# A change to a kernel

A Trainium2 kernel in raw Bass. Each change is traced through the code before it is run; then its result is given, and at the end why.

## The inputs

From the reference program:

~~~python
kernel_name = 'mk_adj_resnorm_d1_adj_r2_cad4e9'
_drawn_inputs = setup_inputs
def setup_inputs(seed: int=0):
    np.random.seed(seed)
    _w = jnp.asarray
    def _rec_inputs():
        import jax
        import jax.numpy as jnp
        _gk = jax.random.key(seed)
        x = -0.0002928 + 1 * jax.random.normal(jax.random.fold_in(_gk, 1), (4096, 256), jnp.float32)
        _a = jax.random.bernoulli(jax.random.fold_in(_gk, 2), 0.000488281, (4096, 4096))
        _af = _a.astype(jnp.float32)
        adj = _af
        return (x, adj)
    x, adj = _rec_inputs()
    def _L0_gnn_setup():
        import jax, jax.numpy as jnp
        import numpy as np
        SIZE_U = 2048
        SIZE_V = 2048
        N = SIZE_U + SIZE_V
        C_IN = 256
        C_OUT = 256
        EDGE_P = 0.005
        LEAKY_SLOPE = 0.01
        def _xavier_uniform(key, shape):
            fan_in, fan_out = shape
            lim = float(np.sqrt(6.0 / (fan_in + fan_out)))
            return jax.random.uniform(key, shape, jnp.float32, minval=-lim, maxval=lim)
        key = jax.random.key(seed)
        k1, k2, k3, k4 = jax.random.split(key, 4)
        x = jax.random.normal(k1, (N, C_IN), jnp.float32)
        adj = (jax.random.uniform(k2, (N, N)) < EDGE_P).astype(jnp.float32)
        weightr = _xavier_uniform(k3, (C_IN, C_OUT))
        weightd = _xavier_uniform(k4, (C_IN, C_OUT))
        bias = jnp.zeros((C_OUT,), jnp.float32)
        return {'x': x, 'adj': adj, 'weightr': weightr, 'weightd': weightd, 'bias': bias}
    _L0_gnn_all = _L0_gnn_setup()
    _L0_gnn_in = {k: v for k, v in _L0_gnn_all.items() if k in ('weightr', 'weightd', 'bias')}
    del _L0_gnn_all
    return {'x': x, 'adj': adj, 'L0_gnn_weightr': _L0_gnn_in['weightr'], 'L0_gnn_weightd': _L0_gnn_in['weightd'], 'L0_gnn_bias': _L0_gnn_in['bias']}
def setup_inputs(seed=0):
    import zlib
    import numpy as np
    out = dict(_drawn_inputs(seed))
    spreads = {'L0_gnn_bias': (0.0, 0.1)}
    factors = {}
    for name, (base, spread) in spreads.items():
        noise = np.random.default_rng([zlib.crc32(name.encode()), seed]).standard_normal(out[name].shape)
        drawn = base * np.exp(spread * noise) if base else spread * noise
        out[name] = jnp.asarray(drawn.astype(out[name].dtype))
    for name, factor in factors.items():
        out[name] = (out[name] * factor).astype(out[name].dtype)
    return out
~~~

## The kernel

This version passes the check below. Parts that the changes do not touch are left out, as marked.

~~~python
import concourse.bass as bass
from concourse import mybir
from contextlib import ExitStack
N = 4096
C = 256
P = 128
TILES = N // P
HALF = TILES // 2
KC = C // P
GROUP = 4
GROUPS = TILES // GROUP
SLOPE = 0.01
EPS = 1e-5
WIDTHS = (1280, 1408, 1408)
NS = len(WIDTHS)
STARTS = tuple(sum(WIDTHS[:s]) for s in range(NS))
K = 8
KS = K + 1
PAY = K + 2
ROW = N + NS * K
BATCH = 4
BATCHES = TILES // BATCH
BP = BATCH * NS
RAW = 3
CAP = 4
LIST_LAG = 6
# ... lines 27 to 38 stand in the diff
    todo = {R: [0, 1] for R in range(0, TILES, 2)}
    order, visits = [], []
    for t in range(TILES):
        now, seen = [], []
        for R, left in todo.items():
            near = [s for s in left if t >= max(table_at[s], lists_at[R])]
            if near == [0] and lists_at[R] >= table_at[1]:
                near = []
            if near and len(now) + 2 * len(near) <= CAP:
                now += [(R + v, s) for v in range(2) for s in near]
                seen += [(R + v, tuple(near)) for v in range(2)]
                todo[R] = [s for s in left if s not in near]
        order.append(now)
        visits.append(seen)
    full = [R + v for R, left in todo.items() if left for v in range(2)]
    rest = [R for R in range(TILES) if R not in full]
    ends = rest + full
    first = [(R, s) for R in full for s in todo[R // 2 * 2]]
    late = first[:2] + [(R, NS - 1) for R in rest] + first[2:] + [(R, NS - 1) for R in full]
    lasts = {R: (*todo[R // 2 * 2], NS - 1) for R in ends}
    return order, late, visits, ends, lasts
def sparse_path(nc, ctx, x, adj, wr, wd, bias, out, flag):
    f32 = mybir.dt.float32
    f16 = mybir.dt.float16
    bf16 = mybir.dt.bfloat16
    u32 = mybir.dt.uint32
    ALU = mybir.AluOpType
    ACT = mybir.ActivationFunctionType
    AX = mybir.AxisListType
    def sb(name, shape, dt=f32):
        return ctx.enter_context(nc.sbuf_tensor("s_" + name, shape, dt))
    def sem(name):
        return ctx.enter_context(nc.semaphore("s_" + name))
    GATHERS, LATE, VISITS, ENDS, LASTS = make_plan()
    N_EARLY = sum(map(len, VISITS))
    def visits_of(t):
        return VISITS[t] if 0 <= t < TILES else []
    stage_segs = [visit for now in VISITS for visit in now] + [(R, LASTS[R]) for R in ENDS]
    earlier = [max((m for m in range(k) if stage_segs[m][0] == R), default=-1) for k, (R, _) in enumerate(stage_segs)]
    stage_of = {(R, s): k for k, (R, segs) in enumerate(stage_segs) for s in segs}
    ringed = [g for now in GATHERS + [LATE] for g in now]
    place = {g: n for n, g in enumerate(ringed)}
    built = [(R, s) for R, segs in stage_segs for s in segs]
# ... lines 82 to 87 stand in the diff
    acc = sb("acc", [P, TILES, C])
    ring = sb("ring", [P, RING, C])
    spread = sb("spread", [P, S_RING, P])
    junk = sb("junk", [P, ROW], bf16)
    x_early = sb("x_early", [P, 2, BATCH, C])
    x_cols = sb("x_cols", [P, 2, 2 * KC, P])
    weights = sb("weights", [P, 2, KC, C])
    bias_rows = sb("bias_rows", [P, C])
    ident = sb("ident", [P, P])
    ones = sb("ones", [P, P])
    before = sb("before", [P, P], f16)
    minus_next = sb("minus_next", [P, P], f16)
    lane_cells = sb("lane_cells", [P, P, BP], f16)
# ... lines 101 to 107 stand in the diff
    valid = sb("valid", [P, BP, K], f16)
    pay = sb("pay", [P, BP, PAY + 1], f16)
    steps = sb("steps", [P, BP, PAY + 1], f16)
    reach = sb("reach", [P, P, BP], f16)
    mask = sb("mask", [P, BP, KS])
    kk = sb("kk", [P, BP])
    count = sb("count", [P, TILES * NS], f16)
    start = sb("start", [P, TILES * NS], f16)
# ... lines 116 to 121 stand in the diff
    marks = sb("marks", [P, 4])
    stats = sb("stats", [P, Z_PAIRS, 24])
# ... lines 124 to 129 stand in the diff
    starts_ps = list_bank[:, 0:BP]
    steps_cols = list_bank[:, 64:64 + BP * (PAY + 1)]
    lane_cols = list_bank[:, 256:256 + BP * (PAY + 1)].rearrange("p (b k) -> p b k", k=PAY + 1)
    raw_ld = [[sem(f"raw_ld{b}{s}") for s in range(NS)] for b in range(RAW)]
# ... lines 134 to 143 stand in the diff
    reach_ok, steps_ok, lane_ps, lane_ok = sem("reach_ok"), sem("steps_ok"), sem("lane_ps"), sem("lane_ok")
    ring_ld = [sem(f"ring_ld{k}") for k in range(RING)]
    spread_ok, y_ps, acc_ok, u_ok = sem("spread_ok"), sem("y_ps"), sem("acc_ok"), sem("u_ok")
    root_ok, diag_ok = sem("root_ok"), sem("diag_ok")
    var_ok, rstd_ok, shift_ok, y_ok = sem("var_ok"), sem("rstd_ok"), sem("shift_ok"), sem("y_ok")
    stored = [sem(f"stored{k}") for k in range(Z_PAIRS)]
# ... lines 150 to 156 stand in the diff
        return raw[:, b, first * C:(first + m) * C]
    def y_pair(k):
        return y_banks[(N_EARLY + 2 * k) % Y_BUFS // 2][:, :]
    def y_ps_of(k):
        return y_banks[k % Y_BUFS // 2][:, k % 2 * C:(k % 2 + 1) * C]
    def stat(k, n, m=1):
        return stats[:, k % Z_PAIRS, n:n + m]
    def stat_group(q, n, m):
        ks = GROUPS_END[q]
        first = ks[0] % Z_PAIRS
        return stats[:, first:first + len(ks), n:n + m]
    def z_pair(k, v=0, m=2):
        first = (2 * (k % Z_PAIRS) + v) * C
        return raw[:, 1, first:first + m * C]
    def seg_cols(t, s, more=0):
        first = STARTS[s] + s * K
        return raw[:, t % RAW, first:first + WIDTHS[s] + more]
    def rows_of(R, s):
        n = place[R, s]
        return ring[:, n % RING, :], ring_ld[n % RING], 16 * (n // RING + 1)
    def cells_of(j):
        return slice(j * BP, (j + 1) * BP)
# ... lines 179 to 185 stand in the diff
            def load_x(g):
                sp.dma_start(x_early[:, g % 2], x_v[:, g * BATCH:(g + 1) * BATCH, :]).then_inc(x_ld[g % 2], 16)
            def load_w(s, w):
                sp.dma_start(weights[:, s], w.rearrange("(k p) n -> p k n", p=P)).then_inc(w_ld[s], 16)
            load_x(0)
            for t in range(TILES):
                if t >= RAW:
                    sp.wait_ge(sum_ok, t - RAW + 1)
                    sp.wait_ge(find_ok, t - RAW + 1)
                for s in range(NS):
                    sp.dma_start(seg_cols(t, s), adj[t * P:(t + 1) * P, STARTS[s]:STARTS[s] + WIDTHS[s]]).then_inc(
                        raw_ld[t % RAW][s], 16)
                if t == 0:
                    load_w(0, wr)
                if t == 2:
                    load_w(1, wd)
                    sp.wait_ge(consts, N_CONSTS)
                    for s in range(NS):
                        sp.dma_start(tables[s][WIDTHS[s]:WIDTHS[s] + 1, :], zeros[:, :]).then_inc(zero_st, 16)
                    sp.dma_start(bias_rows[:, :], bias.partition_broadcast(P)).then_inc(bias_ld, 16)
                g = t // BATCH + 1
                if t % BATCH == 0 and g < BATCHES:
# ... lines 208 to 229 stand in the diff
        def _(act):
            def turn_out(m):
                act.wait_ge(xT_ps, m + 1)
                if m >= 2:
                    act.wait_ge(h_ps, m - 1)
                nc.scalar.copy(x_cols[:, m % 2].rearrange("p k r -> p (k r)"), xT_bank[:, :]).then_inc(xT_ok, 1)
            def scale_rows(m):
                act.wait_ge(pow_ok, m + 1)
                act.wait_ge(h_ps, m + 1)
                for v in range(2):
                    t = 2 * m + v
                    nc.scalar.activation(acc[:, t, :], h_banks[m % 2][:, v * C:(v + 1) * C], ACT.Copy,
                                         scale=dinv[:, t:t + 1]).then_inc(g_ok, 1)
            def store_rows(m):
                act.wait_ge(g_ok, 2 * m + 2)
                for t in (2 * m, 2 * m + 1):
                    act.dma_start(table_rows(t), acc[:, t, :]).then_inc(row_st[m], 16)
# ... lines 247 to 253 stand in the diff
                        act.wait_ge(sum_ok, t)
                    nc.scalar.activation(junk[:, :], raw[:, t % RAW, :], ACT.Abs,
                                         accum_out=sums[:, t:t + 1]).then_inc(sum_ok, 1)
                m = t // 2
                if t % 2 == 0 and 1 <= m <= TILES // 2:
                    scale_rows(m - 1)
                if t % 2 == 1 and m + 1 < TILES // 2:
                    turn_out(m + 1)
                if t % 2 == 0 and 1 <= m <= TILES // 2:
                    store_rows(m - 1)
                for R, _ in visits_of(t - 3):
                    act.wait_ge(y_ps, stage // 2 * 2 + 2)
                    act.wait_ge(row_st[R // 2], 32)
# ... lines 267 to 273 stand in the diff
                    act.wait_ge(stored[k % Z_PAIRS], 16 * (k // Z_PAIRS))
                nc.scalar.copy(z_pair(k), y_pair(k)).then_inc(u_ok, 1)
            def normal(k):
                act.wait_ge(shift_ok, group_of[k] + 1)
                for v in range(2):
# ... lines 279 to 289 stand in the diff
                g = 2 * m // BATCH
                pe.wait_ge(x_ld[g % 2], 16 * (g // 2 + 1))
                if m >= 1:
                    pe.wait_ge(xT_ok, m)
                for v in range(2):
                    for k in range(KC):
                        i = nc.tensor.transpose(xT_bank[:, (v * KC + k) * P:(v * KC + k + 1) * P],
                                                x_early[:, g % 2, 2 * m % BATCH + v, k * P:(k + 1) * P], ident[:, :])
                i.then_inc(xT_ps, 1)
            def make_rows(m):
                side = m // (HALF // 2)
                pe.wait_ge(w_ld[side], 16)
                pe.wait_ge(xT_ok, m + 1)
                if m >= 2:
                    pe.wait_ge(g_ok, 2 * m - 2)
                for v in range(2):
                    for k in range(KC):
                        i = nc.tensor.matmul(h_banks[m % 2][:, v * C:(v + 1) * C], x_cols[:, m % 2, v * KC + k, :],
                                             weights[:, side, k, :], start=(k == 0), stop=(k == KC - 1))
                i.then_inc(h_ps, 1)
            def starts_batch(j):
                pe.wait_ge(count_ok, j + 1)
                if j >= 1:
                    pe.wait_ge(lane_ok, j)
                nc.tensor.matmul(starts_ps, before[:, :], count[:, cells_of(j)],
                                 start=True, stop=True).then_inc(start_ps, 1)
            def steps_batch(j):
                pe.wait_ge(pay_ok, j + 1)
                nc.tensor.matmul(steps_cols, minus_next[:, :], pay[:, :, :].rearrange("p b k -> p (b k)"),
                                 start=True, stop=True).then_inc(steps_ps, 1)
            def lanes_batch(j):
                pe.wait_ge(reach_ok, j + 1)
                pe.wait_ge(steps_ok, j + 1)
                for b in range(BP):
                    i = nc.tensor.matmul(lane_cols[:, b, :], reach[:, :, b], steps[:, b, :], start=True, stop=True)
                i.then_inc(lane_ps, 1)
            def add_rows(k):
                R, segs = stage_segs[k]
                if k >= Y_BUFS and k % 2 == 0:
                    if k - Y_BUFS < N_EARLY:
                        pe.wait_ge(acc_ok, k - Y_BUFS + 2)
                    else:
                        pe.wait_ge(u_ok, (k - Y_BUFS - N_EARLY) // 2 + 1)
                if k == 0:
                    pe.wait_ge(bias_ld, 16)
                if earlier[k] >= 0:
                    pe.wait_ge(acc_ok, earlier[k] + 1)
                else:
# ... lines 338 to 344 stand in the diff
                for s in segs:
                    rows, landed, value = rows_of(R, s)
                    pe.wait_ge(landed, value)
                    i = nc.tensor.matmul(y_ps_of(k), spread[:, built_at[R, s] % S_RING, :], rows,
                                         start=False, stop=s == segs[-1], skip_group_check=True)
                i.then_inc(y_ps, 1)
            pe.wait_ge(consts, N_CONSTS)
            turn_x(0)
            stage = 0
            for t in range(TILES + AFTER):
                j = t // BATCH - 1
                if t % BATCH == 1 and 0 <= j < BATCHES:
                    lanes_batch(j)
                if t % 2 == 0 and t < TILES:
                    make_rows(t // 2)
                if t % BATCH == 0 and 0 <= j < BATCHES:
                    starts_batch(j)
                if t % 2 == 0 and t + 2 < TILES:
                    turn_x(t // 2 + 1)
                if t % BATCH == 0 and 0 <= j < BATCHES:
                    steps_batch(j)
                for _ in visits_of(t - 2):
                    add_rows(stage)
# ... lines 368 to 370 left out
            while stage < len(stage_segs):
                add_rows(stage)
                stage += 1
        @block.gpsimd
        def _(pool):
            nc.gpsimd.memset(ident[:, :], 0.0).then_inc(consts, 1)
            nc.gpsimd.memset(before[:, :], 1.0).then_inc(consts, 1)
            nc.gpsimd.memset(minus_next[:, :], 0.0).then_inc(consts, 1)
            for s in range(NS):
                first = STARTS[s] + s * K + WIDTHS[s]
                i = nc.gpsimd.memset(raw[:, :, first:first + K], 1.0)
# ... lines 382 to 389 left out
            nc.gpsimd.memset(half_neg[:, :], -0.5).then_inc(consts, 1)
            pool.wait_ge(consts, 9)
            nc.gpsimd.affine_select(out=ident[:, :], in_=ident[:, :], compare_op=ALU.not_equal, fill=1.0, base=0,
# ... lines 393 to 403 left out
            tables_seen = 0
            def gather(R, s):
                nonlocal lists_seen, tables_seen
                if R // BATCH + 1 > lists_seen:
                    lists_seen = R // BATCH + 1
                    pool.wait_ge(lane_ok, lists_seen)
                if tables_seen == 0:
                    pool.wait_ge(zero_st, 16 * NS)
                pairs = (STARTS[s] + WIDTHS[s] + P) // (2 * P)
                for m in range(tables_seen, pairs):
                    pool.wait_ge(row_st[m], 32)
                tables_seen = max(tables_seen, pairs)
                rows, landed, _ = rows_of(R, s)
                if place[R, s] >= RING:
                    pool.wait_ge(y_ps, stage_of[ringed[place[R, s] - RING]] + 1)
                nc.gpsimd.indirect_dma_start(
                    rows, None, tables[s],
                    bass.IndirectOffsetOnAxis(ap=lane_idx[:, R * NS + s:R * NS + s + 1], axis=0)).then_inc(landed, 16)
            def make_diag(k):
                n = first_no[k]
                R = stage_segs[k][0]
                pool.wait_ge(root_ok, R // 2 + 1)
                if n >= DIAGS:
# ... lines 427 to 452 stand in the diff
                nc.gpsimd.tensor_tensor(stat_group(q, 18, 2), stat_group(q, 16, 2),
                                        half_neg[:, 0:2 * m].rearrange("p (k v) -> p k v", v=2),
# ... lines 455 to 466 stand in the diff
                finish(ended)
                ended += 1
        @block.vector
        def _(dve):
            links = [0]
            def then(i):
                links[0] += 1
                i.then_inc(link, 1)
                dve.wait_ge(link, links[0])
            nc.vector.memset(ones[:, :], 1.0)
            for s in range(NS):
                nc.vector.memset(widths[:, :, s], float(WIDTHS[s]))
                i = nc.vector.memset(pay[:, s::NS, K:K + 1], float(WIDTHS[s]))
            then(i)
            dve.wait_ge(consts, N_CONSTS)
            then(nc.vector.tensor_scalar(pay[:, :, K + 2], own_lane[:, :].broadcast_to([P, BP]), 1.0, None, ALU.mult))
            def find(t, s):
                dve.wait_ge(raw_ld[t % RAW][s], 16 * (t // RAW + 1))
                return nc.vector.max_index(found[:, t // BATCH % 2, t % BATCH, s, :], ones[:, 0:K], seg_cols(t, s, K))
            def count_batch(j):
                if j >= 1:
                    dve.wait_ge(steps_ps, j)
                    dve.wait_ge(start_ps, j)
                cells = found[:, j % 2].rearrange("p b s k -> p (b s) k")
                limit = widths[:, :, :].rearrange("p b s -> p (b s)").unsqueeze(2).broadcast_to([P, BP, K])
                nc.vector.tensor_tensor(valid[:, :, :], cells, limit, ALU.is_lt)
                then(nc.vector.tensor_tensor(pay[:, :, 0:K], cells, limit, ALU.min))
                with nc.allow_low_precision("counts up to 8"):
                    nc.vector.tensor_reduce(count[:, cells_of(j)], valid[:, :, :], AX.X, ALU.add).then_inc(count_ok, 1)
            def starts_of(j):
                dve.wait_ge(start_ps, j + 1)
                then(nc.vector.tensor_copy(start[:, cells_of(j)], starts_ps))
                nc.vector.tensor_scalar(pay[:, :, K + 1], start[:, cells_of(j)], -1.0, None, ALU.mult).then_inc(pay_ok, 1)
# ... lines 500 to 508 left out
            def lanes_of(j):
                dve.wait_ge(lane_ps, j + 1)
                nc.vector.tensor_copy(lane_row[:, cells_of(j)], lane_cols[:, :, K + 2])
                then(nc.vector.tensor_scalar(kk[:, :], lane_cols[:, :, K + 1], own_lane[:, :], float(K),
                                             ALU.add, ALU.min))
                then(nc.vector.tensor_tensor(mask[:, :, :], slots[:, :].unsqueeze(1).broadcast_to([P, BP, KS]),
                                             kk[:, :].unsqueeze(2).broadcast_to([P, BP, KS]), ALU.is_equal))
                then(nc.vector.tensor_tensor(mask[:, :, :], mask[:, :, :], lane_cols[:, :, 0:KS], ALU.mult))
                with nc.allow_low_precision("whole numbers up to 1408"):
                    nc.vector.tensor_reduce(lane_idx[:, cells_of(j)], mask[:, :, :], AX.X, ALU.add).then_inc(lane_ok, 1)
            n_built = 0
            def build(k):
                nonlocal n_built
                R, segs = stage_segs[k]
                dve.wait_ge(lane_ok, R // BATCH + 1)
                for s in segs:
                    if n_built >= S_RING:
                        dve.wait_ge(y_ps, stage_of[built[n_built - S_RING]] + 1)
                    nc.vector.tensor_scalar(spread[:, n_built % S_RING, :], lanes32[:, :],
                                            lane_row[:, R * NS + s:R * NS + s + 1], None,
                                            ALU.is_equal).then_inc(spread_ok, 1)
                    n_built += 1
            stage = 0
            for t in range(TILES + 1):
                j = t // BATCH - 1
                for s in range(NS):
                    if t < TILES:
                        i = find(t, s)
                        if s == NS - 1:
                            i.then_inc(find_ok, 1)
                    if t % BATCH == 0 and 0 <= j < BATCHES and s == 0:
                        starts_of(j)
                        reach_of(j)
                    if t % BATCH == 0 and 0 <= j < BATCHES and s == 1:
                        steps_of(j)
                    if t % BATCH == 1 and 0 <= j < BATCHES and s == 1:
                        lanes_of(j)
                for _ in visits_of(t - 1):
                    build(stage)
                    stage += 1
                if t % BATCH == BATCH - 1:
                    dve.wait_ge(find_ok, t + 1)
                    count_batch(t // BATCH)
            dve.wait_ge(count_ok, BATCHES)
# ... lines 553 to 560 stand in the diff
            then(nc.vector.tensor_tensor(checks[:, :], start[:, :], count[:, :], ALU.add))
            then(nc.vector.tensor_reduce(marks[:, 1:2], checks[:, :], AX.X, ALU.max))
            then(nc.vector.tensor_scalar(marks[:, 1:2], marks[:, 1:2], float(P), None, ALU.is_gt))
            then(nc.vector.tensor_scalar(marks[:, 0:1], marks[:, 0:1], 1.0, None, ALU.is_lt))
            dve.wait_ge(lane_ok, BATCHES)
            nc.vector.tensor_tensor(marks[:, 2:3], marks[:, 0:1], marks[:, 1:2], ALU.max).then_inc(bad_ok, 1)
# ... lines 567 to 583 stand in the diff
                                                       z_pair(k, v, 1), ALU.mult, ALU.add)
                then(i)
# ... lines 586 to 591 stand in the diff
            def means(q, which):
                return stat_group(q, 12, 4).rearrange("p k (v t) -> p k v t", t=2)[:, :, :, which]
            def shift(q):
# ... lines 595 to 619 stand in the diff
    f32 = mybir.dt.float32
    ALU = mybir.AluOpType
    ACT = mybir.ActivationFunctionType
    AX = mybir.AxisListType
    def sb(name, shape):
        return ctx.enter_context(nc.sbuf_tensor("g_" + name, shape, f32))
    def pb(name, shape):
        return ctx.enter_context(nc.psum_tensor("g_" + name, shape, f32))
    def sem(name):
        return ctx.enter_context(nc.semaphore("g_" + name))
    adj_rows = [sb(f"adj_rows{u}", [P, N]) for u in range(2)]
    x_rows = [sb(f"x_rows{u}", [P, C]) for u in range(2)]
    x_cols = [sb(f"x_cols{u}", [P, KC * P]) for u in range(2)]
    adj_cols = [sb(f"adj_cols{u}", [P, GROUP * P]) for u in range(2)]
    weights = sb("weights", [P, 2, KC, C])
    feats = sb("feats", [P, TILES, C])
    bias_rows = sb("bias_rows", [P, C])
    ident = sb("ident", [P, P])
    deg = sb("deg", [P, 4])
    dinv = sb("dinv", [P, TILES])
    minus_half = sb("minus_half", [P, 1])
    z = sb("z", [P, 4, C])
    stats = sb("stats", [P, 16])
    y = [sb(f"y{u}", [P, C]) for u in range(2)]
    cols_ps = [pb(f"cols_ps{u}", [P, GROUP * P]) for u in range(2)]
    prod_ps = [pb(f"prod_ps{u}", [P, C]) for u in range(2)]
    const_ld = sem("const_ld")
    ident_ok = sem("ident_ok")
    a_ld = [sem(f"a_ld{u}") for u in range(2)]
    a_xT_ps = sem("a_xT_ps")
    a_xT = sem("a_xT")
    a_prod = sem("a_prod")
    a_deg = sem("a_deg")
    a_pow = sem("a_pow")
    a_feat = sem("a_feat")
    dve_step = sem("dve_step")
    b_ld = [sem(f"b_ld{u}") for u in range(2)]
    b_T_ps = sem("b_T_ps")
    b_T = sem("b_T")
    b_prod = sem("b_prod")
    b_read = sem("b_read")
    b_var = sem("b_var")
    b_rstd = sem("b_rstd")
    b_y = sem("b_y")
    b_st = [sem(f"b_st{u}") for u in range(2)]
    LINKS_A = 3
    LINKS_B = 6
    with nc.Block() as block:
        @block.sync
        def _(sp):
            for s, w in enumerate((wr, wd)):
                sp.dma_start(weights[:, s], w.rearrange("(k p) n -> p k n", p=P)).then_inc(const_ld, 16)
            sp.dma_start(bias_rows[:, :], bias.partition_broadcast(P)).then_inc(const_ld, 16)
            def load(rows, ld):
                for u, r in enumerate(rows):
                    sp.dma_start(x_rows[u][:, :], x[bass.ds(r * P, P), :]).then_inc(ld[u], 16)
                    sp.dma_start(adj_rows[u][:, :], adj[bass.ds(r * P, P), :]).then_inc(ld[u], 16)
            load((0, 1), a_ld)
            with sp.Fori(1, TILES // 2) as pair:
                i = pair * 2
                sp.wait_ge(a_feat, i)
                load((i, i + 1), a_ld)
            sp.wait_ge(a_feat, TILES)
            load((0, 1), b_ld)
            with sp.Fori(1, TILES // 2) as pair:
                i = pair * 2
                sp.wait_ge(b_read, i)
                load((i, i + 1), b_ld)
        @block.scalar
        def _(act):
# ... lines 690 to 700 left out
        @block.tensor
        def _(pe):
            pe.wait_ge(ident_ok, 3)
            pe.wait_ge(const_ld, 48)
            for s in range(2):
                with pe.Fori(s * HALF // 2, (s + 1) * HALF // 2) as pair:
                    i = pair * 2
                    for u in range(2):
                        pe.wait_ge(a_ld[u], i * 16 + 32)
                        for k in range(KC):
                            t = nc.tensor.transpose(cols_ps[u][:, k * P:(k + 1) * P],
                                                    x_rows[u][:, k * P:(k + 1) * P], ident[:, :])
# ... lines 713 to 719 left out
            def transposes(u, g):
                for j in range(GROUP):
                    c = g * GROUP + j
                    t = nc.tensor.transpose(cols_ps[g % 2][:, j * P:(j + 1) * P],
                                            adj_rows[u][:, c * P:(c + 1) * P], ident[:, :])
# ... lines 725 to 739 left out
        @block.gpsimd
        def _(pool):
            nc.gpsimd.memset(minus_half[:, :], -0.5).then_inc(ident_ok, 1)
            nc.gpsimd.memset(ident[:, :], 0.0).then_inc(ident_ok, 1)
            pool.wait_ge(ident_ok, 2)
            nc.gpsimd.affine_select(out=ident[:, :], in_=ident[:, :], compare_op=ALU.not_equal, fill=1.0, base=0,
                                    pattern=[[-1, P]], channel_multiplier=1).then_inc(ident_ok, 1)
            with pool.Fori(0, TILES // 2) as pair:
                i = pair * 2
                for u in range(2):
                    pool.wait_ge(a_deg, i + u + 1)
                    nc.gpsimd.tensor_tensor(deg[:, 2:3], deg[:, 1:2], minus_half[:, :], ALU.pow).then_inc(a_pow, 1)
            with pool.Fori(0, TILES // 2) as pair:
                i = pair * 2
                for u in range(2):
                    pool.wait_ge(b_var, i + u + 1)
                    nc.gpsimd.tensor_tensor(stats[:, 13:14], stats[:, 12:13], minus_half[:, :],
                                            ALU.pow).then_inc(b_rstd, 1)
# ... lines 758 to 761 left out
        @block.vector
        def _(dve):
            with dve.Fori(0, TILES // 2) as pair:
                i = pair * 2
                for u in range(2):
# ... lines 767 to 773 left out
                    link(nc.vector.reduce_sum(deg[:, 0:1], adj_rows[u][:, :], axis=AX.X))
                    nc.vector.tensor_scalar(deg[:, 1:2], deg[:, 0:1], 1.0, 1e-38, ALU.add, ALU.max).then_inc(a_deg, 1)
                    link(nc.vector.tensor_scalar(deg[:, 3:4], deg[:, 0:1], 1.0, 0.0, ALU.add, ALU.is_gt))
                    dve.wait_ge(a_pow, t + 1)
                    link(nc.vector.tensor_tensor(dinv[:, bass.ds(t, 1)], deg[:, 2:3], deg[:, 3:4], ALU.mult))
                    dve.wait_ge(a_prod, t + 1)
                    nc.vector.tensor_scalar(feats[:, bass.ds(t, 1), :], prod_ps[u][:, :], dinv[:, bass.ds(t, 1)],
                                            None, ALU.mult).then_inc(a_feat, 1)
            dve.wait_ge(const_ld, 48)
            with dve.Fori(0, TILES // 2) as pair:
                i = pair * 2
                for u in range(2):
# ... lines 786 to 792 left out
                    link(nc.vector.tensor_tensor(z[:, 0, :], prod_ps[u][:, :], feats[:, bass.ds(t, 1), :], ALU.add))
                    link(nc.vector.scalar_tensor_tensor(z[:, 1, :], z[:, 0, :], dinv[:, bass.ds(t, 1)],
                                                        bias_rows[:, :], ALU.mult, ALU.add))
                    link(nc.vector.scalar_tensor_tensor(z[:, 2, :], z[:, 1, :], SLOPE, z[:, 1, :], ALU.mult, ALU.max))
                    dve.wait_ge(b_ld[u], i * 16 + 32)
                    nc.vector.tensor_tensor(z[:, 3, :], z[:, 2, :], x_rows[u][:, :], ALU.add).then_inc(b_read, 1)
                    dve.wait_ge(b_read, t + 1)
                    link(nc.vector.bn_stats(stats[:, 0:6], z[:, 3, :]))
                    nc.vector.tensor_tensor(stats[:, 6:8], stats[:, 1:3], stats[:, 4:6], ALU.add)
                    link(nc.vector.tensor_tensor(stats[:, 8:9], stats[:, 1:2], stats[:, 4:5], ALU.subtract))
                    nc.vector.tensor_scalar(stats[:, 9:10], stats[:, 6:7], 0.5, None, ALU.mult)
                    nc.vector.tensor_scalar(stats[:, 11:12], stats[:, 7:8], 1.0 / C, EPS, ALU.mult, ALU.add)
                    link(nc.vector.tensor_tensor(stats[:, 10:11], stats[:, 8:9], stats[:, 8:9], ALU.mult))
                    nc.vector.scalar_tensor_tensor(stats[:, 12:13], stats[:, 10:11], 0.25, stats[:, 11:12],
                                                   ALU.mult, ALU.add).then_inc(b_var, 1)
                    dve.wait_ge(b_rstd, t + 1)
                    nc.vector.tensor_scalar(y[u][:, :], z[:, 3, :], stats[:, 9:10], stats[:, 13:14],
                                            ALU.subtract, ALU.mult).then_inc(b_y, 1)
# ... lines 811 to 819 left out
def kernel(**inputs):
# ... lines 821 to 826 left out
    for name in _INS:
        a = _np.ascontiguousarray(inputs[name])
        arrays[f"in_{name}_dram"] = a
        args.append(nc.dram_tensor(f"in_{name}_dram", a.shape, _mybir.dt.from_np(a.dtype), kind="ExternalInput").ap())
    args.append(nc.dram_tensor("out_0_dram", (N, C), _mybir.dt.float32, kind="ExternalOutput").ap())
# ... lines 832 to 834 left out
~~~

## The check

Each version is built for the chip and then run in the instruction-level simulator with its race detector on. The run must end, and the outputs must be finite and agree with the reference within bounds. A version can fail by a data race, a semaphore race, a deadlock, NaN or inf, wrong values, a read of memory that it has not written, or a refusal by the build. The simulator fills memory that was never written with NaN and refuses most reads of bytes that still belong to an earlier tile.

## Change 1, to the kernel above

~~~diff
--- before.py
+++ after.py
@@ -27,12 +27,14 @@
 TABLE_LAG = 3
 RING = 40
 S_RING = 20
-DIAGS = 4
+DIAGS = 8
+DIAG_AHEAD = 2
 Y_BUFS = 8
 AFTER = 3
 Z_PAIRS = 8
-U_AHEAD = 5
-S_AHEAD = 8
+U_AHEAD = 2
+S_AHEAD = 12
+X_AHEAD = 8
 def make_plan():
     lists_at = [BATCH * (R // BATCH) + LIST_LAG for R in range(TILES)]
     table_at = [(STARTS[s] + WIDTHS[s]) // P + TABLE_LAG - 1 for s in range(NS)]
@@ -82,6 +84,10 @@
     built_at = {g: n for n, g in enumerate(built)}
     firsts = [k for k, m in enumerate(earlier) if m < 0]
     first_no = {k: n for n, k in enumerate(firsts)}
+    EARLY_DIAGS = sum(k < N_EARLY for k in firsts)
+    stages_at = [0]
+    for now in VISITS:
+        stages_at.append(stages_at[-1] + len(now))
     built_upto = [max(built_at[R, s] for s in segs) + 1 for R, segs in stage_segs]
     tables = [nc.dram_tensor(f"rows{s}", [WIDTHS[s] + 1, C], f32, kind="Internal").ap() for s in range(NS)]
     raw = sb("raw", [P, RAW, ROW])
@@ -101,7 +107,7 @@
     lanes32 = sb("lanes32", [P, P])
     slots = sb("slots", [P, KS])
     own_lane = sb("own_lane", [P, 1])
-    half_neg = sb("half_neg", [P, 4])
+    half_neg = sb("half_neg", [P, 8])
     zeros = sb("zeros", [1, C])
     widths = sb("widths", [P, BATCH, NS])
     found = sb("found", [P, 2, BATCH, NS, K], u32)
@@ -116,6 +122,7 @@
     lane_row = sb("lane_row", [P, TILES * NS])
     lane_idx = sb("lane_idx", [P, TILES * NS], u32)
     sums = sb("sums", [P, TILES])
+    parts = sb("parts", [P, NS + 1])
     deg = sb("deg", [P, TILES])
     dinv = sb("dinv", [P, TILES])
     checks = sb("checks", [P, TILES * NS])
@@ -124,6 +131,7 @@
     root = sb("root", [P, TILES])
     diag = sb("diag", [P, DIAGS, P])
     HALF_X = TILES // 2
+    assert ENDS == list(range(TILES))
     xT_bank, h_even, h_odd, list_bank, *y_banks = [
         ctx.enter_context(nc.psum_tensor(f"s_bank{k}", [P, 512], f32)) for k in range(8)]
     h_banks = (h_even, h_odd)
@@ -134,10 +142,11 @@
     x_ld = [sem(f"x_ld{g}") for g in range(2)]
     w_ld = [sem(f"w_ld{k}") for k in range(2)]
     bias_ld, zero_st = sem("bias_ld"), sem("zero_st")
-    xl_ld = [sem(f"xl_ld{k}") for k in range(2)]
+    xl_ld = [sem(f"xl_ld{k}") for k in range(X_AHEAD)]
     row_st = [sem(f"row_st{t}") for t in range(TILES // 2)]
     consts = sem("consts")
     sum_ok, find_ok = sem("sum_ok"), sem("find_ok")
+    parts_ok, two_ok, end_diag = sem("parts_ok"), sem("two_ok"), sem("end_diag")
     deg_ok, pow_ok = sem("deg_ok"), sem("pow_ok")
     xT_ps, xT_ok, h_ps, g_ok = sem("xT_ps"), sem("xT_ok"), sem("h_ps"), sem("g_ok")
     count_ok, start_ps, pay_ok, steps_ps = sem("count_ok"), sem("start_ps"), sem("pay_ok"), sem("steps_ps")
@@ -150,7 +159,7 @@
     link, bad_ok, bad_ps, flag_ok = sem("link"), sem("bad_ok"), sem("bad_ps"), sem("flag_ok")
     N_CONSTS = 14
     PAIRS = TILES // 2
-    GROUPS_END = [(2 * q, 2 * q + 1) for q in range(TILES // 4 - 1)] + [(TILES // 2 - 2,), (TILES // 2 - 1,)]
+    GROUPS_END = [(0, 1, 2, 3), (4, 5, 6, 7), (8, 9, 10, 11), (12, 13), (14,), (15,)]
     group_of = {k: q for q, ks in enumerate(GROUPS_END) for k in ks}
     def x_late(n, m=2):
         b, first = (2, n) if n < HALF_X else (0, n - HALF_X)
@@ -179,7 +188,7 @@
     def table_rows(t):
         s = max(s for s in range(NS) if STARTS[s] <= t * P)
         return tables[s][t * P - STARTS[s]:(t + 1) * P - STARTS[s], :]
-    with nc.Block() as block:
+    with nc.Block(no_gpsimd_drain=True) as block:
         @block.sync
         def _(sp):
             x_v = x.rearrange("(t p) n -> p t n", p=P)
@@ -208,22 +217,23 @@
                     if g >= 2:
                         sp.wait_ge(xT_ps, BATCH // 2 * (g - 1))
                     load_x(g)
-            for part in range(2):
-                sp.wait_ge(sum_ok, TILES - 2 + part)
-                sp.wait_ge(find_ok, TILES - 2 + part)
-                n = part * HALF_X
-                while n < (part + 1) * HALF_X:
-                    m = 1
-                    while n + m < (part + 1) * HALF_X and ENDS[n + m] == ENDS[n] + m:
-                        m += 1
-                    sp.dma_start(x_late(n, m).rearrange("p (t n) -> p t n", n=C),
-                                 x_v[:, ENDS[n]:ENDS[n] + m, :]).then_inc(xl_ld[part], 16)
-                    n += m
+            def load_late(k):
+                sp.dma_start(x_late(2 * k).rearrange("p (t n) -> p t n", n=C),
+                             x_v[:, 2 * k:2 * k + 2, :]).then_inc(xl_ld[k % X_AHEAD], 16)
+            sp.wait_ge(sum_ok, TILES)
+            sp.wait_ge(find_ok, TILES)
+            sp.wait_ge(row_st[PAIRS - 1], 32)
+            for k in range(X_AHEAD):
+                if k == X_AHEAD // 2:
+                    sp.wait_ge(y_ps, N_EARLY + 2)
+                load_late(k)
             out_v = out.rearrange("(m v p) n -> m p v n", v=2, p=P)
             for k in range(TILES // 2):
                 sp.wait_ge(y_ok, k + 1)
                 sp.dma_start(out_v[ENDS[2 * k] // 2],
                              z_pair(k).rearrange("p (v n) -> p v n", v=2)).then_inc(stored[k % Z_PAIRS], 16)
+                if k + X_AHEAD < PAIRS:
+                    load_late(k + X_AHEAD)
             for k in range(Z_PAIRS):
                 sp.wait_ge(stored[k], 16 * PAIRS // Z_PAIRS)
         @block.scalar
@@ -247,7 +257,15 @@
             turn_out(0)
             stage = 0
             for t in range(TILES + AFTER):
-                if t < TILES:
+                if t == TILES - 1:
+                    act.wait_ge(sum_ok, t)
+                    for s in range(NS):
+                        act.wait_ge(raw_ld[t % RAW][s], 16 * (t // RAW + 1))
+                        first = STARTS[s] + s * K
+                        i = nc.scalar.activation(junk[:, first:first + WIDTHS[s] + K], seg_cols(t, s, K), ACT.Abs,
+                                                 accum_out=parts[:, s:s + 1]).then_inc(parts_ok, 1)
+                    act.wait_ge(parts_ok, NS)
+                elif t < TILES:
                     for s in range(NS):
                         act.wait_ge(raw_ld[t % RAW][s], 16 * (t // RAW + 1))
                     if t >= 1:
@@ -267,7 +285,6 @@
                     nc.scalar.copy(acc[:, R, :], y_ps_of(stage)).then_inc(acc_ok, 1)
                     stage += 1
             act.wait_ge(find_ok, TILES)
-            act.wait_ge(sum_ok, TILES)
             def sums_out(k):
                 act.wait_ge(y_ps, N_EARLY + 2 * k + 2)
                 if k >= Z_PAIRS:
@@ -279,11 +296,15 @@
                     i = nc.scalar.activation(z_pair(k, v, 1), z_pair(k, v, 1),
                                              ACT.Identity, bias=stat(k, 20 + v), scale=stat(k, 18 + v))
                 i.then_inc(y_ok, 1)
-            for k in range(PAIRS + U_AHEAD):
-                if k < PAIRS:
-                    sums_out(k)
-                if k >= U_AHEAD:
-                    normal(k - U_AHEAD)
+            turned = 0
+            for k in range(PAIRS):
+                sums_out(k)
+                for _ in range(2):
+                    if GROUPS_END[group_of[turned]][-1] <= k - U_AHEAD:
+                        normal(turned)
+                        turned += 1
+            for k in range(turned, PAIRS):
+                normal(k)
         @block.tensor
         def _(pe):
             def turn_x(m):
@@ -338,7 +359,10 @@
                     pe.wait_ge(g_ok, R + 1)
                 nc.tensor.matmul(y_ps_of(k), ident[:, :], acc[:, R, :], start=True, stop=False, skip_group_check=True)
                 if k in first_no:
-                    pe.wait_ge(diag_ok, first_no[k] + 1)
+                    if k < N_EARLY:
+                        pe.wait_ge(diag_ok, first_no[k] + 1)
+                    else:
+                        pe.wait_ge(end_diag, first_no[k] - EARLY_DIAGS + 1)
                     nc.tensor.matmul(y_ps_of(k), diag[:, first_no[k] % DIAGS, :], bias_rows[:, :],
                                      start=False, stop=False, skip_group_check=True)
                 pe.wait_ge(spread_ok, built_upto[k])
@@ -427,26 +451,37 @@
                     pool.wait_ge(y_ps, firsts[n - DIAGS] + 1)
                 nc.gpsimd.tensor_scalar(diag[:, n % DIAGS, :], ident[:, :], root[:, R:R + 1], None,
                                         ALU.mult).then_inc(diag_ok, 1)
-            seen = 0
+            def degrees(m):
+                both = slice(2 * m, 2 * m + 2)
+                if m < PAIRS - 1:
+                    pool.wait_ge(sum_ok, 2 * m + 2)
+                    nc.gpsimd.tensor_scalar(deg[:, both], sums[:, both], 1.0 - NS * K, None, ALU.add).then_inc(deg_ok, 1)
+                else:
+                    pool.wait_ge(sum_ok, 2 * m + 1)
+                    nc.gpsimd.tensor_scalar(deg[:, 2 * m:2 * m + 1], sums[:, 2 * m:2 * m + 1], 1.0 - NS * K, None, ALU.add)
+                    pool.wait_ge(parts_ok, NS - 1)
+                    nc.gpsimd.tensor_tensor(parts[:, NS:NS + 1], parts[:, 0:1], parts[:, 1:2], ALU.add).then_inc(two_ok, 1)
+                    pool.wait_ge(two_ok, 1)
+                    pool.wait_ge(parts_ok, NS)
+                    nc.gpsimd.tensor_scalar(deg[:, 2 * m + 1:2 * m + 2], parts[:, NS - 1:NS], parts[:, NS:NS + 1],
+                                            1.0 - NS * K, ALU.add, ALU.add).then_inc(deg_ok, 1)
+                pool.wait_ge(deg_ok, m + 1)
+                nc.gpsimd.tensor_tensor(dinv[:, both], deg[:, both], half_neg[:, 0:2], ALU.pow).then_inc(pow_ok, 1)
+            def roots(m):
+                both = slice(2 * m, 2 * m + 2)
+                pool.wait_ge(pow_ok, m + 1)
+                nc.gpsimd.tensor_tensor(root[:, both], deg[:, both], dinv[:, both], ALU.mult).then_inc(root_ok, 1)
             for t in range(TILES):
                 if t % 2 == 1:
-                    m = t // 2
-                    both = slice(2 * m, 2 * m + 2)
-                    pool.wait_ge(sum_ok, t + 1)
-                    nc.gpsimd.tensor_scalar(deg[:, both], sums[:, both], 1.0 - NS * K, None, ALU.add).then_inc(deg_ok, 1)
-                    pool.wait_ge(deg_ok, m + 1)
-                    nc.gpsimd.tensor_tensor(dinv[:, both], deg[:, both], half_neg[:, 0:2], ALU.pow).then_inc(pow_ok, 1)
+                    degrees(t // 2)
                 for R, s in GATHERS[t]:
                     gather(R, s)
-                if t % 2 == 1:
-                    m = t // 2
-                    both = slice(2 * m, 2 * m + 2)
-                    pool.wait_ge(pow_ok, m + 1)
-                    nc.gpsimd.tensor_tensor(root[:, both], deg[:, both], dinv[:, both], ALU.mult).then_inc(root_ok, 1)
-                for _ in VISITS[t]:
-                    if seen in first_no:
-                        make_diag(seen)
-                    seen += 1
+                if t % 2 == 1 and t < TILES - 1:
+                    roots(t // 2)
+                if t + DIAG_AHEAD < TILES:
+                    for k in range(stages_at[t + DIAG_AHEAD], stages_at[t + DIAG_AHEAD + 1]):
+                        if k in first_no:
+                            make_diag(k)
             def finish(q):
                 m = len(GROUPS_END[q])
                 pool.wait_ge(var_ok, q + 1)
@@ -455,12 +490,11 @@
                                         ALU.pow).then_inc(rstd_ok, 1)
             ended = 0
             end_at = {R: max(n for n, g in enumerate(LATE) if g[0] == R) for R in ENDS}
-            tail_firsts = [k for k in firsts if k >= N_EARLY]
             for n, (R, s) in enumerate(LATE):
                 gather(R, s)
-                if n >= 24 and tail_firsts:
-                    make_diag(tail_firsts.pop(0))
-                while ended < len(GROUPS_END) and end_at[ENDS[2 * GROUPS_END[ended][-1] + 1]] <= n - 10:
+                if n == 1:
+                    roots(PAIRS - 1)
+                while ended < len(GROUPS_END) and end_at[ENDS[2 * GROUPS_END[ended][-1] + 1]] <= n - 12:
                     finish(ended)
                     ended += 1
             while ended < len(GROUPS_END):
@@ -553,8 +587,8 @@
             with nc.allow_low_precision("counts"):
                 then(nc.vector.tensor_reduce(checks[:, 0:TILES], count[:, :].rearrange("p (t s) -> p t s", s=NS), AX.X,
                                              ALU.add))
-            dve.wait_ge(sum_ok, TILES)
-            then(nc.vector.scalar_tensor_tensor(checks[:, 0:TILES], checks[:, 0:TILES], float(NS * K), sums[:, :],
+            dve.wait_ge(deg_ok, PAIRS)
+            then(nc.vector.scalar_tensor_tensor(checks[:, 0:TILES], checks[:, 0:TILES], 1.0, deg[:, :],
                                                 ALU.add, ALU.is_equal))
             then(nc.vector.tensor_reduce(marks[:, 0:1], checks[:, 0:TILES], AX.X, ALU.min))
             lanes_of(BATCHES - 1)
@@ -567,17 +601,16 @@
             for k in range(S_AHEAD):
                 build(N_EARLY + k)
             dve.wait_ge(root_ok, PAIRS)
-            X_PARTS = []
-            for part in range(2):
-                runs = [n for n in range(part * HALF_X, (part + 1) * HALF_X)
-                        if n == part * HALF_X or ENDS[n] != ENDS[n - 1] + 1]
-                X_PARTS.append(len(runs))
+            for k in firsts[EARLY_DIAGS:]:
+                n, R = first_no[k], stage_segs[k][0]
+                dve.wait_ge(y_ps, firsts[n - DIAGS] + 1)
+                nc.vector.tensor_scalar(diag[:, n % DIAGS, :], ident[:, :], root[:, R:R + 1], None,
+                                        ALU.mult).then_inc(end_diag, 1)
             def ending(k):
                 zk = z_pair(k)
                 dve.wait_ge(u_ok, k + 1)
                 then(nc.vector.scalar_tensor_tensor(zk, zk, SLOPE, zk, ALU.mult, ALU.max))
-                part = 2 * k // HALF_X
-                dve.wait_ge(xl_ld[part], 16 * X_PARTS[part])
+                dve.wait_ge(xl_ld[k % X_AHEAD], 16 * (k // X_AHEAD + 1))
                 for v in range(2):
                     R = ENDS[2 * k + v]
                     i = nc.vector.scalar_tensor_tensor(z_pair(k, v, 1), x_late(2 * k + v, 1), root[:, R:R + 1],
@@ -586,6 +619,8 @@
                 for v in range(2):
                     i = nc.vector.bn_stats(stat(k, 6 * v, 6), z_pair(k, v, 1))
                 then(i)
+                if k and k == GROUPS_END[group_of[k]][0]:
+                    shift(group_of[k] - 1)
                 for v in range(2):
                     i = nc.vector.bn_aggr(stat(k, 12 + 2 * v, 2), stat(k, 6 * v, 6))
                 then(i)
@@ -595,25 +630,19 @@
                 dve.wait_ge(rstd_ok, q + 1)
                 nc.vector.scalar_tensor_tensor(stat_group(q, 20, 2), means(q, 0), -1.0, stat_group(q, 18, 2),
                                                ALU.mult, ALU.mult).then_inc(shift_ok, 1)
-            shifted = 0
-            for k in range(TILES // 2):
+            for k in range(PAIRS):
                 for v in range(2):
                     if 2 * k + S_AHEAD + v < TILES:
                         build(N_EARLY + 2 * k + S_AHEAD + v)
                 ending(k)
                 q = group_of[k]
-                while shifted < q:
-                    shift(shifted)
-                    shifted += 1
                 if k == GROUPS_END[q][-1]:
                     first, m = GROUPS_END[q][0], len(GROUPS_END[q])
                     nc.vector.scalar_tensor_tensor(
                         stat_group(q, 16, 2),
                         deg[:, 2 * first:2 * (first + m)].rearrange("p (k v) -> p k v", v=2), EPS, means(q, 1),
                         ALU.mult, ALU.add).then_inc(var_ok, 1)
-            while shifted < len(GROUPS_END):
-                shift(shifted)
-                shifted += 1
+            shift(len(GROUPS_END) - 1)
             dve.wait_ge(bad_ps, 1)
             nc.vector.tensor_scalar(flag[:, :], list_bank[:, 0:1], 0.0, None, ALU.is_gt).then_inc(flag_ok, 1)
 def dense_path(nc, ctx, x, adj, wr, wd, bias, out):
~~~

### Trace

1. The diff, in order.
- Constants: DIAGS 4→8, DIAG_AHEAD=2, U_AHEAD 5→2, S_AHEAD 8→12, X_AHEAD=8.
- Plan: EARLY_DIAGS, stages_at, `assert ENDS == list(range(TILES))`.
- Buffers: half_neg [P,8], parts [P,4], diag [P,8,P].
- Semaphores: eight xl_ld, parts_ok, two_ok, end_diag. GROUPS_END has six groups. Block takes `no_gpsimd_drain=True`.
- SP: late x loads go per pair, behind sum_ok, find_ok, row_st and y_ps.
- ACT: tile 31 is summed in three segments into parts; `act.wait_ge(sum_ok, TILES)` is removed; the end loop is reordered.
- PE: tail stages wait on end_diag.
- Pool: degrees/roots, diags two tiles ahead, no tail diags, finish delayed to n - 12.
- DVE: checks read deg, tail diags are built here, xl_ld waits are per slot, shift moves.

2. Plan values. table_at[0] = 10+2 = 12 and table_at[1] = 21+2 = 23. lists_at is 6, 10, 14, 18, 22, 26, 30, 34 for each four rows. At most two single-segment row pairs, or one double, fit per t under CAP=4. Trips: t=12 takes R0,R2; t=13 R4,R6; t=14 R8,R10; t=18 R12,R14; t=22 R16,R18, all for segment 0. Segment 1 for R0..R18 takes t=23 to 27. R20, R22, R24, R26 take both segments at t=28, 29, 30, 31. R28 and R30 are never seen, since 34 > 31. So full = [28..31], rest = 0..27, ENDS = 0..31, and the assertion holds. N_EARLY = 20+20+8 = 48. firsts has 28 early entries and 4 tail entries, so EARLY_DIAGS = 28.

3. Diags ahead on Pool. Can a diag wait for a stage whose gather Pool has not yet issued? At t=12 Pool gathers R0..R3, then makes n=8..11 for the visit at t=14, waiting y_ps up to firsts[3]+1 = 4. Those stages need gathers already issued at t=12. For n=20 (R20, made at t=26) the wait is on firsts[12], visited at t=18. The last early diag, n=27, is made at t=29 and needs root_ok 14, which roots(13) gives at t=27. Visits at t=0 and 1 are empty, so skipping them loses nothing. No cycle here.

4. Tail diags on DVE: n = 28..31 go to slots 4..7 after y_ps reaches firsts[20..23]+1, all early stages. root_ok 16 comes from `roots(PAIRS - 1)` after LATE entry n=1. The first two LATE gathers go to ring places whose earlier users are early stages, so nothing there needs the DVE diags first. PE waits end_diag 1..4 for them. Order is given.

5. half_neg: finish takes 2*m columns with m at most 4, so eight columns suffice. The memset is of `half_neg[:, :]`, all eight. SBUF growth is 2 KiB for diag plus 32 bytes. The large printed buffers (raw 49440, ring 40960, acc 32768, spread 10240, junk 8240 and smaller ones) leave the total far below 208 KiB.

6. The last tile's sum on ACT. It waits `act.wait_ge(sum_ok, t)` with t=31, so the previous activation over junk is done. Then three activations write disjoint junk ranges and parts columns 0, 1, 2, each with `.then_inc(parts_ok, 1)`. Every column is written before Pool reads it: `parts_ok, NS - 1` covers columns 0 and 1, two_ok covers column 3, `parts_ok, NS` covers column 2. deg[:,31] is p0+p1+p2+1-24, as sums+1-24 was. The memset pads of ones are inside seg_cols(t, s, K), so -NS*K is right. checks compares count+1 with deg, which matches the old count+24 == sums.

7. What does this branch do to sum_ok? The old loop ran `accum_out=sums[:, t:t + 1]).then_inc(sum_ok, 1)` for t = 0..31, giving 32. The new code reaches that line only under `elif t < TILES:`, that is for t = 0..30. The branch for t=31 has no sum_ok increment: its only increments are of parts_ok, and the hunk ends it at `act.wait_ge(parts_ok, NS)`. So the printed increments of sum_ok total 31.

8. Who waits for sum_ok, and for how much?
- SP loads: t - RAW + 1, at most 29. Met.
- Pool degrees: 2*m+2 for m up to 14, so at most 30; then 2*15+1 = 31. Met.
- ACT: `act.wait_ge(sum_ok, t)` up to 31. Met; the final wait for TILES was removed.
- DVE checks: moved to `dve.wait_ge(deg_ok, PAIRS)`. Met, with deg_ok reaching 16.
- SP before the late loads: `sp.wait_ge(sum_ok, TILES)`, that is 32. The value stays 31.

9. Could another place add the missing one? Increments of sum_ok in the printed code are only ACT's activation. The unprinted ranges in sparse_path lie in Pool's constant setup, PE's loop end and DVE's reach/steps functions; none is shown to touch it, and the 32 of the passing code are fully accounted for by ACT's loop (the old removed wait asked for exactly TILES).

10. Consequence. SP stops at that wait, so load_late(0) is never issued and xl_ld[0] stays 0. DVE in ending(0) waits `xl_ld[0] >= 16` for ever. var_ok never comes, Pool stops in finish(0), ACT stops at normal(0) on shift_ok, and the stores never leave SP. All of this holds on every schedule.

11. Remaining places, briefly. Slots beyond the wait: load_late(k) for k≥8 goes to raw bank 0, k<8 to bank 2, and z_pair to bank 1, so the regions are disjoint. The second four loads wait y_ps N_EARLY+2, which PE can reach without SP. In degrees(15) the deg column 30 write has no increment of its own, but it precedes column 31 on Pool, on the same partitions and therefore the same cores, with two waits between. shift(q-1) inside ending(k) waits rstd_ok, which needs finish(q-1); Pool's finish follows LATE gathers whose ring waits depend only on PE progress. What `no_gpsimd_drain` does the Trainium skill does not say.

12. Weighing. No earlier race or illegal operand was found in the part that runs. The certain fault is SP's wait for sum_ok 32 against 31 increments, which stops the end phase. The forecast is a hang.

Verdict before the run: it deadlocks (chance of passing: 4 in 100).

### Result

The version deadlocked.

~~~text
DeadlockException: Deadlock detected!
simulate(): machine quiescent with 22 timeline(s) still parked — deadlock:
  core 0 I-1617: parked on SemWait { wait: SyncWait { sync_type: semaphore, id: 199, ant_name: Some("s_spread_ok"), wait_mode: sem_ge_imm, wait_value: Some(71), wait_reg: None }, receive_overhead_ns: 12 }
  core 0 I-2237: parked on SemWait { wait: SyncWait { sync_type: semaphore, id: 205, ant_name: Some("s_var_ok"), wait_mode: sem_ge_imm, wait_value: Some(1), wait_reg: None }, receive_overhead_ns: 35 }
  core 0 I-229: parked on SemWait { wait: SyncWait { sync_type: semaphore, id: 140, ant_name: Some("s_sum_ok"), wait_mode: sem_ge_imm, wait_value: Some(32), wait_reg: None }, receive_overhead_ns: 0 }
  core 0 I-2927: parked on SemWait { wait: SyncWait { sync_type: semaphore, id: 115, ant_name: Some("s_xl_ld0"), wait_mode: sem_ge_imm, wait_value: Some(16), wait_reg: None }, receive_overhead_ns: 7 }
  core 0 I-767: parked on SemWait { wait: SyncWait { sync_type: semaphore, id: 207, ant_name: Some("s_shift_ok"), wait_mode: sem_ge_imm, wait_value: Some(1), wait_reg: None }, receive_overhead_ns: 8 }
[cut]
~~~

## Trying a fix

Steps 7 to 10 found this fault. I-229 is SP at `sp.wait_ge(sum_ok, TILES)`, asking 32 of 31 increments; I-2927 waits for s_xl_ld0, I-2237 for s_var_ok and I-767 for s_shift_ok behind it. The late loads overwrite banks 2 and 0 only, last used by tiles 29 and 30, so 31 is the right count.

~~~diff
--- before.py
+++ after.py
@@ -221,5 +221,5 @@
                 sp.dma_start(x_late(2 * k).rearrange("p (t n) -> p t n", n=C),
                              x_v[:, 2 * k:2 * k + 2, :]).then_inc(xl_ld[k % X_AHEAD], 16)
-            sp.wait_ge(sum_ok, TILES)
+            sp.wait_ge(sum_ok, TILES - 1)
             sp.wait_ge(find_ok, TILES)
             sp.wait_ge(row_st[PAIRS - 1], 32)
~~~

The wait asks for 31, which tiles 0 to 30 supply, and still covers the last ACT reads of raw banks 2 and 0. Tile 31 lies in bank 1, which no late load writes. The wait for s_spread_ok 71 should then clear as DVE passes ending(0) and builds more. The remaining risk is the end phase that the hang hid: group order, reuse of the stats slots, and the Block option. Counts there appear to close without a cycle. Chance of passing: 85 in 100.

The patched version passed the check.

The pass confirms that a wait for 31 ends the hang and that the end phase behind it keeps the check's rules in the simulator; the patched version was not run on a chip. The patch cures the fault and gives up no part of change 1. It adds no order: SP's later wait, for `row_st[PAIRS - 1]`, already comes after ACT's sum of tile 31. The printed code shows no other wait to mend.

## Why change 1 failed

A wait for at least a count is met only if the program raises the semaphore that far. Before change 1 the sum loop raised `sum_ok` on all 32 trips, so a wait for `TILES` could be met.

A chip would hang as well (not run): the count follows from the code, and the Trainium skill's page on debugging hangs lists unsatisfiable semaphore waits as a cause.

The trace in hindsight. The forecast was right. Steps 7 and 8 decided it, and step 10 predicted the parked waits of DVE, Pool and ACT behind SP.

Step 11 is false where it says "with two waits between": three stand between the writes of `deg` columns 30 and 31, namely `parts_ok, NS - 1`, `two_ok, 1` and `parts_ok, NS`. Nothing hangs on it.

Step 9 rested on left-out lines for other increments of `sum_ok`; the wait parked at 32 agrees with it. Step 11 argued the `shift` and `finish` order from PE's progress without following PE's own wait on DVE's `spread_ok`. The patched version keeps that order and `no_gpsimd_drain=True`, and its pass settles both doubts for the simulator only.

To carry over. When a change makes any trip of a loop skip an increment, recount that semaphore's final value and compare it with every wait on it, on every engine.
